# A change to a kernel

A Trainium2 kernel in raw Bass. Each change is traced through the code before it is run; then its result is given, and at the end why.

## The inputs

From the reference program:

~~~python
kernel_name = 'mk_xattn_ffn_d2_seqx_r4_e7d21c'
~~~

The reference program's inputs, by name, type and shape:

~~~text
x: float32 [4, 1024, 256]
ctx_1024: float32 [4, 154, 256]
mask_Bx1x1xS2_ik0: int32 [4, 1, 1, 154]
L0_xattn_W: float32 [256, 512]
L0_xattn_b: float32 [256]
L0_ffn_Wg: float32 [8, 256]
L0_ffn_W1: float32 [8, 512, 256]
L0_ffn_W2: float32 [8, 256, 512]
L0_ffn_W3: float32 [8, 512, 256]
L1_xattn_W_out: float32 [256, 256]
L1_ffn_w_gate: float32 [768, 256]
L1_ffn_w_up: float32 [768, 256]
L1_ffn_w_down: float32 [256, 768]
~~~

## The kernel

This version passes the check below. Parts that the changes do not touch are left out, as marked.

~~~python
from contextlib import ExitStack
import numpy as np
# ... lines 3 to 8 stand in the diff
I16 = mybir.dt.int16
U16 = mybir.dt.uint16
ALU = mybir.AluOpType
ACT = mybir.ActivationFunctionType
AX = mybir.AxisListType
P = 128
B, L, D = 4, 1024, 256
N = B * L
NT = N // P
BT = L // P
DC = D // P
S2 = 154
SR = S2 - P
E, CAP, H = 8, 512, 512
HC = H // P
CT = CAP // P
SEG = P // E
ROW = D + E
HEADS, HD = 16, 16
HI = 768
HIC = HI // P
QB = 32
EPS = 1e-5
STEP = 4
NS = NT // STEP
C_ID, C_BLK, C_TRI = 0, P, 2 * P
# ... lines 35 to 40 left out
C_ONE = C_TILE + 2 * P
# ... lines 42 to 62 left out
class Chain:
    def __init__(self, eng, sem):
        self.eng, self.sem, self.n = eng, sem, 0
    def step(self, ins):
        ins.then_inc(self.sem, 1)
        self.n += 1
    def wait(self):
        self.eng.wait_ge(self.sem, self.n)
    def link(self, ins):
        self.step(ins)
        self.wait()
# ... lines 74 to 101 left out
def build(nc, a, out, dump=None):
    with ExitStack() as ctx:
        def sem(name):
            return ctx.enter_context(nc.semaphore(name))
        def sb(stack, name, shape, dt=F32):
            return stack.enter_context(nc.sbuf_tensor(name, shape, dt))
# ... lines 108 to 113 left out
        def global_max(dve, ch, n, turned, at):
            ch.link(dve.tensor_reduce(amax[:], am[:, 0:n], AX.X, ALU.max))
            dve.wait_ge(turned, at + 1)
            ch.link(dve.tensor_reduce(am1[:], bank[3][0:1, 0:P], AX.X, ALU.max))
        def spread_max(pe, chain, turned, first):
            pe.wait_ge(chain, first)
            pe.transpose(bank[3][0:1, 0:P], amax[:], ident).then_inc(turned, 1)
            pe.wait_ge(chain, first + 1)
            pe.matmul(bank[3][:, 512:513], ones[0:1, :], am1[:], start=True, stop=True).then_inc(turned, 1)
        cst = sb(ctx, "cst", [P, C_END])
        ident = cst[:, C_ID:C_ID + P]
        ones = cst[:, C_ONE:C_ONE + P]
        x1 = sb(ctx, "x1", [P, NT, D])
        stats = sb(ctx, "stats", [P, NT, 6])
        mean = sb(ctx, "mean", [P, NT])
        rstd = sb(ctx, "rstd", [P, NT])
# ... lines 130 to 141 left out
        xr = sb(resid, "xr", [P, NT, D])
# ... lines 143 to 147 left out
        scores = sb(l0, "scores", [P, NT, E])
        with ExitStack() as st:
            wx2T = sb(st, "wx2T", [P, DC, D])
            b_bc = sb(st, "b_bc", [P, D])
            ctx_lo = sb(st, "ctx_lo", [P, B, D])
            ctx_hi = sb(st, "ctx_hi", [SR, B, D])
# ... lines 154 to 162 left out
                def _(sp):
                    sp.dma_start(cst[:], a["cst"]).then_inc(cst_in, 16)
                    for b in range(B):
                        sp.dma_start(xr[:, b * BT:(b + 1) * BT, :],
                                     tiles(a["x"])[:, b * BT:(b + 1) * BT, :]).then_inc(x_in[b], 16)
# ... lines 168 to 219 left out
                def _(pool):
                    for b in range(B):
                        pool.wait_ge(x_in[b], 16)
                        pool.wait_ge(bias_bc, b + 1)
                        t = slice(b * BT, (b + 1) * BT)
                        pool.tensor_tensor(x1[:, t, :], xr[:, t, :],
                                           bias[:, b:b + 1, :].broadcast_to([P, BT, D]), ALU.add).then_inc(x1_pre, 1)
        b_xn, b_t, b_xnT, b_mm, b_x1, b_st = (sem(n) for n in ("b_xn", "b_t", "b_xnT", "b_mm", "b_x1", "b_st"))
        b_dve, b_root, b_var = sem("b_dve"), sem("b_root"), sem("b_var")
        with nc.Block() as block:
# ... lines 230 to 252 left out
            def _(pe):
                pe.sem_inc(b_t, 2)
                def turned(s, i):
                    pe.wait_ge(b_xn, s * STEP + STEP)
                    pe.wait_ge(b_xnT, s + 1)
                    for k in range(STEP):
                        for c in range(DC):
                            mm = pe.transpose(bank[i][:, (k * DC + c) * P:(k * DC + c + 1) * P],
                                              xn[i][:, k, c * P:(c + 1) * P], ident)
                    mm.then_inc(b_t, 1)
# ... lines 263 to 285 left out
        with nc.Block() as block:
# ... lines 287 to 315 left out
            def _(pe):
                pe.sem_inc(c_t, 2)
                def turned(s, i):
                    pe.wait_ge(c_xn, s * STEP + STEP)
                    pe.wait_ge(c_xnT, s + 1)
                    for k in range(STEP):
                        for c in range(DC):
                            mm = pe.transpose(bank[i][:, (k * DC + c) * P:(k * DC + c + 1) * P],
                                              xn[i][:, k, c * P:(c + 1) * P], ident)
                    mm.then_inc(c_t, 1)
# ... lines 326 to 335 left out
            def _(act):
                act.sem_inc(c_xnT, 2)
                def copied(s, i):
                    act.wait_ge(c_t, s + 3)
                    act.copy(xnT[i][:].rearrange("p k c t -> p (k c t)"), bank[i][:, :]).then_inc(c_xnT, 1)
                act.preload_act_table(ACT.Exp)
                paired(act, NS, copied)
# ... lines 343 to 455 left out
                def _(act):
                    act.wait_ge(d_dve, 12)
                    act.activation(v[:], sg[:], ACT.Exp, bias=negmax).then_inc(d_act, 1)
# ... lines 459 to 493 left out
        with ExitStack() as st:
# ... lines 495 to 509 left out
            with nc.Block() as block:
                @block.sync
                def _(sp):
                    def weights(e, i):
                        sp.wait_ge(e_y, e + 1)
                        sp.dma_start(w1[i][:], a["w1T"][bass.ds(e, 1)].rearrange("o (c p) h -> p (o c) h", p=P)).then_inc(e_w[i], 16)
                        sp.dma_start(w3[i][:], a["w3T"][bass.ds(e, 1)].rearrange("o (c p) h -> p (o c) h", p=P)).then_inc(e_w[i], 16)
                        sp.dma_start(w2[i][:], a["w2T"][bass.ds(e, 1)].rearrange("o (c p) d -> p (o c) d", p=P)).then_inc(e_w[i], 16)
                    paired(sp, E, weights)
# ... lines 519 to 559 left out
                def _(act):
                    act.sem_inc(e_xc, 1)
                    def copied(e, i):
                        act.wait_ge(e_xT, e + 3)
                        act.copy(xgT[i][:].rearrange("p c t -> p (c t)"), bank[0][:, :]).then_inc(e_xc, 1)
# ... lines 565 to 573 left out
                def _(pe):
                    pe.sem_inc(e_xT, 2)
                    pe.sem_inc(e_y, 2)
                    def turned(e, i):
# ... lines 578 to 602 left out
        with ExitStack() as st:
# ... lines 604 to 608 left out
            f_in = [sem(f"f_in{b}") for b in range(B)]
            f_w, f_dve, f_st, f_root, f_var, f_wq, f_wt = (sem(n) for n in ("f_w", "f_dve", "f_st", "f_root", "f_var", "f_wq", "f_wt"))
            wblk = wn[:].rearrange("p (n q) -> p n q", q=QB)
            with nc.Block() as block:
                @block.sync
                def _(sp):
                    for b in range(B):
                        t = slice(b * BT, (b + 1) * BT)
                        sp.dma_start(xr[:, t, :], tiles(x2_dram)[:, t, :]).then_inc(f_in[b], 16)
                @block.scalar
                def _(act):
                    at = 0
# ... lines 621 to 628 left out
                def _(dve):
                    ch = Chain(dve, f_dve)
                    dve.wait_ge(f_w, 48)
                    ch.link(dve.tensor_reduce(wmax[:], wblk, AX.X, ALU.max, apply_absolute_value=True))
                    ch.link(dve.tensor_scalar(wmax[:], wmax[:], 1.0 / 7, 1e-12, ALU.mult, ALU.max))
                    ch.link(dve.reciprocal(winv[:], wmax[:]))
                    ch.link(dve.tensor_tensor(wi[:].rearrange("p (n q) -> p n q", q=QB), wblk,
                                              winv[:].unsqueeze(2).broadcast_to([P, NW // QB, QB]), ALU.mult))
                    dve.tensor_tensor(wblk, wi[:].rearrange("p (n q) -> p n q", q=QB),
                                      wmax[:].unsqueeze(2).broadcast_to([P, NW // QB, QB]), ALU.mult).then_inc(f_wq, 1)
                    for b in range(B):
                        dve.wait_ge(f_in[b], 16)
                        with dve.Fori(b * BT, (b + 1) * BT, 1) as t:
                            dve.bn_stats(stats[:, t, :], xr[:, t, :]).then_inc(f_st, 1)
                    dve.wait_ge(f_st, NT)
                    norm_variance(dve, ch, stats, mean[:], var[:], tmp[:])
                    dve.engine_nop().then_inc(f_var, 1)
                    dve.wait_ge(f_root, 1)
                    norm_rstd(dve, ch, root[:], var[:], rstd[:], tmp[:])
                    for i, wT in enumerate((wupT, wgateT)):
# ... lines 649 to 653 left out
                        dve.tensor_copy(wdownT[:, g * 3:g * 3 + 3, :], bank[g][:, 0:3 * D].rearrange("p (c d) -> p c d", c=3)).then_inc(f_dve, 1)
                @block.tensor
                def _(pe):
                    pe.wait_ge(f_wq, 1)
                    for i in range(2):
                        for c in range(DC):
                            for n in range(HIC):
                                w = wn[:, i * HIC * D + n * D + c * P:i * HIC * D + n * D + (c + 1) * P]
                                mm = pe.transpose(bank[i * DC + c][:, n * P:(n + 1) * P], w, ident)
                            mm.then_inc(f_wt, 1)
                    pe.wait_ge(f_dve, 18)
                    for g in range(2):
                        for c in range(3):
                            for n in range(DC):
                                at = 2 * HIC * D + n * HI + (g * 3 + c) * P
                                mm = pe.transpose(bank[g][:, c * D + n * P:c * D + (n + 1) * P], wn[:, at:at + P], ident)
                        mm.then_inc(f_wt, 1)
        if dump == 2:
            return finish(nc, out, xr, sem)
# ... lines 673 to 681 stand in the diff
            mk_lo, mk_rr, mk_hi = sb(st, "mk_lo", [P, B], I32), sb(st, "mk_rr", [RR, B], I32), sb(st, "mk_hi", [SR, B], I32)
            va_lo, va_rr, va_hi = sb(st, "va_lo", [P, B]), sb(st, "va_rr", [RR, B]), sb(st, "va_hi", [SR, B])
# ... lines 684 to 717 stand in the diff
                    sp.dma_start(ctx_lo[:], a["ctx"][:, 0:P, :].rearrange("b s d -> s b d")).then_inc(g_in, 16)
                    sp.dma_start(ctx_hi[:], a["ctx"][:, P:S2, :].rearrange("b s d -> s b d")).then_inc(g_in, 16)
                    sp.dma_start(woT[:], a["woT"].rearrange("(c p) e -> p c e", p=P)).then_inc(g_in, 16)
                    sp.dma_start(tailones[:], a["tail"]).then_inc(g_in, 16)
                    sp.dma_start(mk_lo[:], a["maskT"][0:P, :]).then_inc(g_mk, 16)
# ... lines 723 to 763 stand in the diff
                        ch.link(dve.tensor_tensor(bi[:], va[:], anyv[0:n, :], ALU.subtract))
# ... lines 765 to 962 stand in the diff
        MAGIC = 1.5 * 2.0 ** 23
        xqT = x1[:].rearrange("p t d -> p (t d)").rearrange("p (c t) -> p c t", c=DC)
        with ExitStack() as st:
            xn = [sb(st, f"hxn{i}", [P, STEP, D]) for i in range(2)]
            h_x3, h_dve, h_st, h_var, h_root, h_xn, h_am, h_pe, h_xq, h_t, h_xqT = (
                sem("h_" + n) for n in "x3 dve st var root xn am pe xq t xqT".split())
            with nc.Block() as block:
                @block.sync
                def _(sp):
                    for b in range(B):
                        t = slice(b * BT, (b + 1) * BT)
                        sp.dma_start(tiles(x3_dram)[:, t, :], xr[:, t, :]).then_inc(h_x3, 16)
                    sp.wait_ge(h_x3, 16 * B)
                @block.vector
                def _(dve):
                    ch = Chain(dve, h_dve)
                    with dve.Fori(0, NT, 1) as t:
                        dve.bn_stats(stats[:, t, :], xr[:, t, :]).then_inc(h_st, 1)
                    dve.wait_ge(h_st, NT)
                    norm_variance(dve, ch, stats, mean[:], var[:], tmp[:])
                    dve.engine_nop().then_inc(h_var, 1)
                    dve.wait_ge(h_root, 1)
                    norm_rstd(dve, ch, root[:], var[:], rstd[:], tmp[:])
                    def normed(s, i):
                        for k in range(STEP):
                            t = s * STEP + k
                            dve.tensor_scalar(xn[i][:, k, :], xr[:, t, :], mean[:, bass.ds(t, 1)], rstd[:, bass.ds(t, 1)],
                                              ALU.subtract, ALU.mult).then_inc(h_xn, 1)
                    def largest(s, i):
# ... lines 992 to 994 left out
                        dve.tensor_reduce(am[:, bass.ds(s, 1)], xn[i][:], AX.XY, ALU.max,
                                          apply_absolute_value=True).then_inc(h_am, 1)
                    dve.sem_inc(h_am, 2)
# ... lines 998 to 1002 left out
                    ch.link(dve.reciprocal(qs[:, 1:2], qs[:, 0:1]))
                    def quantized(s, i):
# ... lines 1005 to 1007 left out
                        dve.tensor_scalar(xn[i][:], xn[i][:], qs[:, 1:2], MAGIC, ALU.mult, ALU.add).then_inc(h_xq, 1)
                    paired(dve, NS, quantized)
                @block.scalar
                def _(act):
# ... lines 1012 to 1014 left out
                    act.sem_inc(h_xqT, 2)
# ... lines 1016 to 1021 left out
                def _(pe):
                    spread_max(pe, h_dve, h_pe, 13)
                    pe.sem_inc(h_t, 2)
                    def turned(s, i):
# ... lines 1026 to 1041 left out
        for stage, wT in (("up", wupT), ("gate", wgateT)):
            i_mm, i_f, i_am, i_dve, i_pe, i_q = (sem(f"{stage}_" + n) for n in "mm f am dve pe q".split())
            with nc.Block() as block:
                @block.tensor
                def _(pe):
                    pe.sem_inc(i_f, PAIRS)
# ... lines 1048 to 1057 left out
                def _(act):
                    with act.Fori(0, NB_, 1) as s:
                        for j in range(PAIRS):
                            act.wait_ge(i_mm, s * PAIRS + j + 1)
                            act.copy(fb[:, j * 2:j * 2 + 2, bass.ds(s * TB_, TB_)],
                                     bank[j][:].rearrange("p (m t) -> p m t", m=2)).then_inc(i_f, 1)
                @block.vector
                def _(dve):
                    ch = Chain(dve, i_dve)
                    with dve.Fori(0, NB_, 1) as s:
                        for j in range(PAIRS):
                            dve.wait_ge(i_f, s * PAIRS + j + 1 + PAIRS)
                            dve.tensor_reduce(am[:, bass.ds(s * PAIRS + j, 1)], fb[:, j * 2:j * 2 + 2, bass.ds(s * TB_, TB_)],
                                              AX.XY, ALU.max, apply_absolute_value=True).then_inc(i_am, 1)
# ... lines 1072 to 1074 left out
                    at = 2 if stage == "up" else 4
# ... lines 1076 to 1136 left out
                def _(act):
                    act.preload_act_table(ACT.Sigmoid)
                    def sigmoid(n, i):
                        act.wait_ge(k_gq, n + 1)
                        act.wait_ge(k_g, n + 1)
                        act.activation(sg[i], gq[i], ACT.Sigmoid, scale=qs[:, 4:5]).then_inc(k_sg, 1)
                    paired(act, NC, sigmoid)
                @block.tensor
                def _(pe):
                    spread_max(pe, k_dve, k_pe, 1)
                    spread_max(pe, k_dve, k_pe, 1 + 1 + 5 + 1)
        upst.close()
        with ExitStack() as st:
            oi = [sb(st, f"oi{i}", [P, HIC, TB_], I16) for i in range(2)]
            oq = [x1[:].rearrange("p t d -> p (t d)")[:, i * 3072:(i + 1) * 3072].rearrange("p (c t) -> p c t", c=HIC) for i in range(2)]
            x3 = [sb(st, f"x3_{i}", [P, STEP, D]) for i in range(2)]
# ... lines 1153 to 1184 left out
                def _(act):
                    act.sem_inc(m_q, 2)
                    def widened(s, i):
                        act.wait_ge(m_i, s + 1)
                        act.wait_ge(m_mm, s + 1)
                        act.copy(oq[i], oi[i][:]).then_inc(m_q, 1)
                    paired(act, NB_, widened)
# ... lines 1192 to 1208 left out
        def _(sp):
            sp.dma_start(out.rearrange("(t p) d -> p t d", p=P), buf[:]).then_inc(o, 16)
            sp.wait_ge(o, 16)
    return nc
def kernel(x, ctx_1024, mask_Bx1x1xS2_ik0, L0_xattn_W, L0_xattn_b, L0_ffn_Wg, L0_ffn_W1, L0_ffn_W2, L0_ffn_W3,
# ... lines 1214 to 1216 left out
    def turned(w):
        return np.ascontiguousarray(np.swapaxes(np.asarray(w), -1, -2))
# ... lines 1219 to 1238 left out
~~~

## The check

Each version is built for the chip and then run in the instruction-level simulator with its race detector on. The run must end, and the outputs must be finite and agree with the reference within bounds. A version can fail by a data race, a semaphore race, a deadlock, NaN or inf, wrong values, a read of memory that it has not written, or a refusal by the build. The simulator fills memory that was never written with NaN and refuses most reads of bytes that still belong to an earlier tile. The race detector takes semaphore waits and drains, with what follows from them, as order. Queue order serves between TensorE's matmuls and transposes, except in the row-tile case below; on another engine it does not order a compute instruction's write after an earlier compute instruction's read, whatever the distance. It also counts as data races, when nothing orders them, two engines on one PSUM bank and 32-partition quadrant, reads included; two matmuls from different row tiles of one tiling mode into one bank and quadrant; and two Pool instructions in which different Q7 cores both read or both write the same 16 partitions, the cores being counted from each operand's start partition. A wait on an engine's compute instruction covers its earlier compute instructions. Most reads of SBUF or PSUM bytes last written under another tensor's name are refused, padding included.

## Change 1, to the kernel above

~~~diff
--- before.py
+++ after.py
@@ -3,6 +3,7 @@
 import concourse.bass as bass
 from concourse import mybir
 F32 = mybir.dt.float32
+F32R = mybir.dt.float32r
 BF16 = mybir.dt.bfloat16
 I32 = mybir.dt.int32
 U32 = mybir.dt.uint32
@@ -673,9 +674,13 @@
         with ExitStack() as st:
             QT = 4
             QN = QT * P
+            NQ = N // QN
             G, GH = 4, 4
-            HW = 32
             RR = GH * SR
+            SW = 64
+            PR = HEADS // 2
+            MROW = 3 * HD
+            MW = 32
             woT = sb(st, "woT", [P, DC, D])
             ctx_lo = sb(st, "actx_lo", [P, B, D])
             ctx_hi = sb(st, "actx_hi", [SR, B, D])
@@ -684,34 +689,36 @@
             sc_lo, sc_rr = sb(st, "sc_lo", [P, B]), sb(st, "sc_rr", [RR, B])
             bi_lo, bi_rr, bi_hi = sb(st, "bi_lo", [P, B]), sb(st, "bi_rr", [RR, B]), sb(st, "bi_hi", [SR, B])
             anyv = sb(st, "anyv", [P, B])
-            kx_lo = sb(st, "kx_lo", [P, HEADS, HW])
-            kx_hi = sb(st, "kx_hi", [SR, HEADS, HW])
-            K = [sb(st, f"K{i}", [P, G, GH, P]) for i in range(2)]
-            Kr = [sb(st, f"Kr{i}", [P, G, GH, SR]) for i in range(2)]
+            kx = [sb(st, f"kx{n}", [n, HEADS, SW], F32R) for n in (P, SR)]
+            kxb = [sb(st, f"kxb{n}", [n, HEADS, MW], BF16) for n in (P, SR)]
+            K = [sb(st, f"K{i}", [P, PR, 2, P], F32R) for i in range(2)]
+            Kr = [sb(st, f"Kr{i}", [P, PR, RR], F32R) for i in range(2)]
             Kb = [sb(st, f"Kb{i}", [P, G, GH, S2], BF16) for i in range(2)]
-            V = [sb(st, f"V{i}", [P, HEADS, HW]) for i in range(2)]
-            Vr = [sb(st, f"Vr{i}", [RR, G, GH, HW]) for i in range(2)]
-            q = sb(st, "q", [P, QT, HEADS, HW])
-            qb = sb(st, "qb", [P, QT, HEADS, HW], BF16)
+            V = [sb(st, f"V{i}", [P, PR, 2, 2 * HD]) for i in range(2)]
+            Vr = [sb(st, f"Vr{i}", [RR, G, GH, HD]) for i in range(2)]
+            mcol = [sb(st, f"mcol{i}", [P, 4]) for i in range(2)]
+            ones2 = sb(st, "ones2", [P, 2, 2 * HD])
+            tailones = sb(st, "tailones", [RR, GH * HD])
+            q = sb(st, "q", [P, QT, HEADS, HD])
+            qb = sb(st, "qb", [P, QT, HEADS, MW], BF16)
+            qx = sb(st, "qx", [P, QT, HEADS, SW], F32R)
             qTb = sb(st, "qTb", [P, QT, G, P], BF16)
-            qT = sb(st, "qT", [P, G, QT, P])
+            qT = sb(st, "qT", [P, PR, QT, P], F32R)
             pr = [sb(st, f"pr{i}", [P, QN]) for i in range(2)]
-            o_sb = sb(st, "o_sb", [P, G, QN])
-            mcol = [sb(st, f"mcol{i}", [P, 4]) for i in range(2)]
-            rec = sb(st, "rec", [P, HEADS])
-            att = [sb(st, f"att{i}", [P, D]) for i in range(2)]
-            attT = [sb(st, f"attT{i}", [P, DC, P]) for i in range(2)]
-            tailones = sb(st, "tailones", [RR, GH * HD])
+            rec = sb(st, "rec", [P, QN])
+            attT = [sb(st, f"attT{i}", [P, QN]) for i in range(2)]
             identb = sb(st, "identb", [P, P], BF16)
-            g_in, g_dve, g_mk, g_any, g_pool = (sem(n) for n in ("g_in", "g_dve", "g_mk", "g_any", "g_pool"))
-            g_mc = sem("g_mc")
+            identr = sb(st, "identr", [P, P], F32R)
+            g_in, g_dve, g_mk, g_any, g_pool, g_set = (sem(n) for n in ("g_in", "g_dve", "g_mk", "g_any", "g_pool", "g_set"))
+            (g_q, g_qb, g_qx, g_tb, g_qTb, g_mx, g_red, g_tf, g_qTa, g_qTd, g_s, g_p, g_pv, g_n, g_pj, g_x3, g_kx, g_kt,
+             g_K, g_mc, g_done, g_go) = (sem("g_" + n) for n in (
+                "q qb qx tb qTb mx red tf qTa qTd s p pv n pj x3 kx kt K mc done go".split()))
             g_vr = [sem(f"g_vr{i}") for i in range(2)]
-            (g_kx, g_kt, g_K, g_v, g_q, g_qb, g_qTb, g_tb, g_mx, g_red, g_tf, g_qT, g_s, g_p, g_pv, g_o, g_ot, g_att,
-             g_at, g_attT, g_pj, g_x3, g_done) = (sem("g_" + n + "_n") for n in (
-                "kx kt K v q qb qTb tb mx red tf qT s p pv o ot att at attT pj x3 done".split()))
             TB, MX, SP_, OO = bank
             half = 512
             units = G * (GH + 1)
+            NKX, NKE = 12, 16
+            MAX_AT = 4
             with nc.Block() as block:
                 @block.sync
                 def _(sp):
@@ -723,41 +730,19 @@
                     sp.dma_start(mk_hi[:], a["maskT"][P:S2, :]).then_inc(g_mk, 16)
                     for h in range(GH):
                         sp.dma_start(mk_rr[h * SR:(h + 1) * SR, :], a["maskT"][P:S2, :]).then_inc(g_mk, 16)
-                    sp.wait_ge(g_pool, 14)
-                    with sp.Fori(0, B // 2, 1) as i:
-                        for b in range(2):
-                            sp.wait_ge(g_done, i * 2 + (b + 1))
-                            for h in range(GH):
-                                sp.dma_start(Vr[b][h * SR:(h + 1) * SR, :, h, 0:HD],
-                                             a["ctx"][bass.ds(i * 2 + b, 1), P:S2, :].rearrange("o s (g h d) -> (o s) g h d", g=G, h=GH)[:, :, h, :]
-                                             ).then_inc(g_vr[b], 16)
+                    sp.wait_ge(g_in, 64)
                 @block.gpsimd
                 def _(pool):
-                    def put(ins):
-                        ins.then_inc(g_pool, 1)
-                    for i in range(2):
-                        put(pool.memset(K[i][:], 0.0))
-                        put(pool.memset(Kr[i][:], 0.0))
-                        put(pool.memset(Kb[i][:], 0.0))
-                        put(pool.memset(V[i][:], 1.0))
-                        put(pool.memset(Vr[i][:], 0.0))
-                        put(pool.memset(kx_lo[:] if i == 0 else kx_hi[:], 0.0))
-                        put(pool.memset(q[:], 0.0) if i == 0 else pool.memset(qb[:], 0.0))
+                    for t in (*K, *Kr, *Kb, *V, *kx, *kxb, qx, qb, ones2):
+                        pool.memset(t[:].bitcast(F32) if t.dtype == F32R else t[:], 0.0).then_inc(g_pool, 1)
                 @block.vector
                 def _(dve):
                     ch = Chain(dve, g_dve)
-                    dve.wait_ge(g_pool, 14)
-                    ch.step(dve.memset(kx_lo[:, :, HD:HD + 1], 1.0))
-                    ch.step(dve.memset(kx_hi[:, :, HD:HD + 1], 1.0))
-                    ch.step(dve.memset(qb[:, :, :, HD + 1:HD + 2], 1.0))
-                    ch.step(dve.tensor_copy(identb[:], ident))
-                    dve.wait_ge(g_in, 64)
-                    for i in range(2):
-                        ch.step(dve.tensor_copy(Vr[i][:, :, :, HD:HW],
-                                                tailones[:].unsqueeze(1).broadcast_to([RR, G, GH * HD]).rearrange("r g (h d) -> r g h d", h=GH)))
                     dve.wait_ge(g_mk, 16 * 6)
                     for m, va in ((mk_lo, va_lo), (mk_hi, va_hi), (mk_rr, va_rr)):
                         ch.step(dve.tensor_scalar(va[:], m[:], 0.0, None, ALU.not_equal))
+                    ch.step(dve.tensor_copy(identb[:], ident))
+                    ch.step(dve.tensor_copy(identr[:], ident))
                     dve.wait_ge(g_any, 1)
                     ch.link(dve.tensor_scalar(anyv[:], TB[:, 0:B], 0.0, None, ALU.is_gt))
                     for va, bi, n in ((va_lo, bi_lo, P), (va_hi, bi_hi, SR), (va_rr, bi_rr, RR)):
@@ -765,198 +750,284 @@
                         ch.link(dve.tensor_scalar(bi[:], bi[:], 1e20, None, ALU.mult))
                     for va, s_ in ((va_lo, sc_lo), (va_rr, sc_rr)):
                         ch.link(dve.tensor_scalar(s_[:], va[:], 1.0 / 16, None, ALU.mult))
-                    dve.sem_inc(g_done, 2)
-                    def keys(b, i):
-                        dve.tensor_copy(kx_lo[:, :, 0:HD], ctx_lo[:, bass.ds(b, 1), :].rearrange("p o (h d) -> p (o h) d", d=HD)).then_inc(g_kx, 1)
-                        dve.tensor_copy(kx_hi[:, :, 0:HD], ctx_hi[:, bass.ds(b, 1), :].rearrange("p o (h d) -> p (o h) d", d=HD)).then_inc(g_kx, 1)
-                        dve.tensor_copy(kx_lo[:, :, HD + 1:HD + 2], bi_lo[:, bass.ds(b, 1)].unsqueeze(1).broadcast_to([P, HEADS, 1])).then_inc(g_kx, 1)
-                        dve.tensor_copy(kx_hi[:, :, HD + 1:HD + 2], bi_hi[:, bass.ds(b, 1)].unsqueeze(1).broadcast_to([SR, HEADS, 1])).then_inc(g_kx, 1)
-                        dve.tensor_copy(V[i][:, :, 0:HD], ctx_lo[:, bass.ds(b, 1), :].rearrange("p o (h d) -> p (o h) d", d=HD)).then_inc(g_v, 1)
+                    dve.wait_ge(g_pool, 15)
+                    for t in kx:
+                        ch.step(dve.tensor_copy(t[:, :, MROW:MROW + 1], ones[0:t.shape[0], 0:HEADS].unsqueeze(2)))
+                    ch.step(dve.memset(qb[:, :, :, HD:HD + 1], 1.0))
+                    for h in range(2):
+                        ch.step(dve.memset(ones2[:, h, h * HD:(h + 1) * HD], 1.0))
+                    ch.wait()
+                @block.tensor
+                def _(pe):
+                    pe.wait_ge(g_dve, 3)
+                    pe.matmul(TB[:, 0:B], ones, va_lo[:], start=True, stop=False)
+                    pe.matmul(TB[:, 0:B], ones[0:SR, :], va_hi[:], start=False, stop=True).then_inc(g_any, 1)
+            def blocks(eng, first, key_prep, body):
+                first()
+                with eng.Fori(0, B // 2, 1) as i:
+                    for b in range(2):
+                        bb = i * 2 + b
+                        for r in range(2):
+                            s = bb * 2 + r
+                            body(s, b, r, s + 1 if (b, r) != (1, 1) else i * -4 + 4)
+                            if r == 0:
+                                key_prep(bb + 1, 1 - b, bb + 1 if b == 0 else i * -2 + 2)
+            with nc.Block() as block:
+                @block.sync
+                def _(sp):
+                    def tails(b, i, at):
+                        sp.wait_ge(g_done, b + 1)
+                        for h in range(GH):
+                            sp.dma_start(Vr[i][h * SR:(h + 1) * SR, :, h, :],
+                                         a["ctx"][bass.ds(at, 1), P:S2, :].rearrange("o s (g h d) -> (o s) g h d", g=G, h=GH)[:, :, h, :]
+                                         ).then_inc(g_vr[i], 16)
+                    blocks(sp, lambda: tails(0, 0, 0), tails, lambda s, b, r, nx: None)
+                    sp.wait_ge(g_vr[0], 16 * GH * 3)
+                    sp.wait_ge(g_vr[1], 16 * GH * 2)
+                @block.gpsimd
+                def _(pool):
+                    def keys(b, i, at):
+                        pool.wait_ge(g_kt, b + 1)
+                        pool.wait_ge(g_done, b + 1)
+                        pool.sem_inc(g_go, 1)
+                        for n, (c, bi) in enumerate(((ctx_lo, bi_lo), (ctx_hi, bi_hi))):
+                            k = c[:, bass.ds(at, 1), :].rearrange("p o (h d) -> p (o h) d", d=HD)
+                            pool.tensor_copy(kx[n][:, :, 0:HD], k).then_inc(g_kx, 1)
+                            pool.tensor_copy(kx[n][:, :, HD:2 * HD], k).then_inc(g_kx, 1)
+                            pool.tensor_copy(kxb[n][:, :, 0:HD], k).then_inc(g_kx, 1)
+                            pool.tensor_copy(kxb[n][:, :, HD:HD + 1], bi[:, bass.ds(at, 1)].unsqueeze(1).broadcast_to([bi.shape[0], HEADS, 1])).then_inc(g_kx, 1)
+                            pool.wait_ge(g_kx, b * NKX + n * 5 + 1)
+                            pool.sem_inc(g_go, 1)
+                            pool.tensor_tensor(kx[n][:, :, 2 * HD:3 * HD], k, kx[n][:, :, 0:HD].bitcast(F32), ALU.subtract).then_inc(g_kx, 1)
+                        for h in range(2):
+                            pool.tensor_copy(V[i][:, :, h, h * HD:(h + 1) * HD],
+                                             ctx_lo[:, bass.ds(at, 1), :].rearrange("p o (n h d) -> p (o n) h d", h=2, d=HD)[:, :, h, :]).then_inc(g_kx, 1)
+                    def split(n):
+                        pool.wait_ge(g_q, n * QT + QT)
+                        pool.sem_inc(g_go, 1)
+                        pool.tensor_copy(qb[:, :, :, 0:HD], q[:]).then_inc(g_qb, 1)
+                        pool.tensor_copy(qx[:, :, :, 0:HD], q[:]).then_inc(g_qx, 1)
+                        pool.tensor_copy(qx[:, :, :, 2 * HD:3 * HD], q[:]).then_inc(g_qx, 1)
+                        pool.wait_ge(g_qx, n * 3 + 2)
+                        pool.sem_inc(g_go, 1)
+                        pool.tensor_tensor(qx[:, :, :, HD:2 * HD], q[:], qx[:, :, :, 0:HD].bitcast(F32), ALU.subtract).then_inc(g_qx, 1)
+                    def first():
+                        keys(0, 0, 0)
+                        split(0)
+                    def body(s, b, r, nx):
+                        pool.wait_ge(g_tf, s * QT + QT)
+                        split(s + 1)
+                    blocks(pool, first, keys, body)
+                @block.vector
+                def _(dve):
+                    def keys(b, i, at):
                         for n, col in enumerate((sc_lo, bi_lo, sc_rr, bi_rr)):
                             rows = P if n < 2 else RR
-                            dve.tensor_copy(mcol[i][0:rows, n:n + 1], col[:, bass.ds(b, 1)]).then_inc(g_mc, 1)
-                        dve.wait_ge(g_kt, b + 1)
+                            dve.wait_ge(g_done, b + 1)
+                            dve.tensor_copy(mcol[i][0:rows, n:n + 1], col[:, bass.ds(at, 1)]).then_inc(g_mc, 1)
+                        dve.wait_ge(g_kt, b + 2)
+                        for t, src in enumerate((TB, MX)):
+                            src = src[:].rearrange("p (n s) -> p n s", n=4)
+                            for h in range(2):
+                                rows = slice(h * SW, (h + 1) * SW)
+                                dve.tensor_copy(K[i][rows, 4 * t:4 * t + 4, h, :], src[rows, :, 0:P]).then_inc(g_K, 1)
+                                for o in range(2):
+                                    at_ = (o * 2 + h) * SR
+                                    dve.tensor_copy(Kr[i][rows, :, :].rearrange("p (t n o) r -> p t n o r", t=2, o=2)[:, t, :, o, at_:at_ + SR],
+                                                    src[rows, :, :].rearrange("p (n o) s -> p n o s", o=2)[:, :, o, P:S2]).then_inc(g_K, 1)
                         for h in range(GH):
-                            r = slice(h * HW, (h + 1) * HW)
-                            src = TB[r, :].rearrange("p (g s) -> p g s", g=G)[:, :, 0:S2]
-                            dve.tensor_copy(K[i][r, :, h, :], src[:, :, 0:P]).then_inc(g_K, 1)
-                            dve.tensor_copy(Kr[i][r, :, h, :], src[:, :, P:S2]).then_inc(g_K, 1)
-                            dve.tensor_copy(Kb[i][r, :, h, :], src).then_inc(g_K, 1)
-                    def queries(s):
-                        dve.wait_ge(g_tf, s * 2 + 1)
+                            rows = slice(h * MW, (h + 1) * MW)
+                            dve.tensor_copy(Kb[i][rows, :, h, :], SP_[rows, 0:G * S2 // 2].bitcast(BF16).rearrange("p (g s) -> p g s", g=G)).then_inc(g_K, 1)
+                    def queries(n, at):
+                        dve.wait_ge(g_qb, n + 1)
+                        dve.wait_ge(g_qx, n * 3 + 1)
                         for k in range(QT):
-                            t = s * QT + k
-                            dve.tensor_scalar(q[:, k, :, 0:HD], xr[:, bass.ds(t, 1), :].rearrange("p o (h d) -> p (o h) d", d=HD),
+                            t = at * QT + k
+                            dve.tensor_scalar(q[:, k, :, :], xr[:, bass.ds(t, 1), :].rearrange("p o (h d) -> p (o h) d", d=HD),
                                               mean[:, bass.ds(t, 1)], rstd[:, bass.ds(t, 1)], ALU.subtract, ALU.mult).then_inc(g_q, 1)
-                    def maxima(s):
+                    def maximum(n, m):
+                        dve.wait_ge(g_mx, n * 16 + m + 1)
+                        k, g = m // G, m % G
+                        dve.tensor_reduce(qx[:, k, g * GH:(g + 1) * GH, MROW].rearrange("p (u h) -> p u h", u=2),
+                                          MX[:].rearrange("p (u x) -> p u x", u=2)[:, :, 0:2 * S2].rearrange("p u (h s) -> p u h s", h=2),
+                                          AX.X, ALU.max, negate=True).then_inc(g_red, 1)
+                    def turned(n):
+                        dve.wait_ge(g_tf, n * QT + QT)
+                        dve.tensor_copy(qT[:, :, QT - 1, :], TB[:].rearrange("p (n t) -> p n t", n=PR)).then_inc(g_qTd, 1)
+                    def divided(s, h):
+                        dve.wait_ge(g_pv, s * units + (h + 1) * (units // 2) + 2)
+                        dve.reciprocal(rec[:], OO[:, half:2 * half]).then_inc(g_n, 1)
+                        dve.wait_ge(g_n, s * 4 + h * 2 + 2)
+                        dve.tensor_tensor(attT[h][:], OO[:, 0:half], rec[:], ALU.mult).then_inc(g_n, 1)
+                    def first():
+                        dve.sem_inc(g_red, 1)
+                        dve.sem_inc(g_n, 1)
+                        dve.sem_inc(g_x3, 1)
+                        dve.sem_inc(g_qb, 1)
+                        dve.sem_inc(g_qx, 1)
                         for k in range(QT):
-                            for g in range(G):
-                                for u in range(2):
-                                    n = (k * G + g) * 2 + u
-                                    dve.wait_ge(g_mx, s * 32 + n + 1)
-                                    dve.tensor_reduce(q[:, k, g * GH + u * 2:g * GH + u * 2 + 2, HD],
-                                                      MX[:, u * half:u * half + 2 * S2].rearrange("p (h s) -> p h s", h=2),
-                                                      AX.X, ALU.max, negate=True).then_inc(g_red, 1)
-                    def turned(s):
-                        for f in range(2):
-                            dve.wait_ge(g_tf, s * 2 + f + 2)
-                            dve.tensor_copy(qT[:, :, f * 2:f * 2 + 2, :], TB[:].rearrange("p (k g t) -> p g k t", k=2, g=G)).then_inc(g_qT, 1)
-                    def output(s):
-                        for k in range(QT):
-                            n = s * QT + k
-                            dve.wait_ge(g_ot, n + 1)
-                            o = OO[:, half:2 * half].rearrange("p (h w) -> p h w", w=HW)
-                            dve.reciprocal(rec[:], o[:, :, HD]).then_inc(g_att, 1)
-                            dve.wait_ge(g_att, n * 2 + 1)
-                            dve.tensor_tensor(att[k % 2][:].rearrange("p (h d) -> p h d", d=HD), o[:, :, 0:HD],
-                                              rec[:].unsqueeze(2).broadcast_to([P, HEADS, HD]), ALU.mult).then_inc(g_att, 1)
-                            dve.wait_ge(g_pj, n + 1)
-                            x = xr[:, bass.ds(n, 1), :].rearrange("p o d -> p (o d)")
-                            dve.tensor_tensor(x, x, TB[:, half:half + D], ALU.add).then_inc(g_x3, 1)
-                    dve.sem_inc(g_tf, 1)
-                    with dve.Fori(0, B // 2, 1) as i:
-                        for b in range(2):
-                            dve.wait_ge(g_done, i * 2 + (b + 1))
-                            keys(i * 2 + b, b)
-                            for r in range(2):
-                                s = (i * 2 + b) * 2 + r
-                                queries(s)
-                                maxima(s)
-                                turned(s)
-                                output(s)
+                            dve.tensor_scalar(q[:, k, :, :], xr[:, k, :].rearrange("p (h d) -> p h d", d=HD),
+                                              mean[:, k:k + 1], rstd[:, k:k + 1], ALU.subtract, ALU.mult).then_inc(g_q, 1)
+                        keys(0, 0, 0)
+                        for m in range(16):
+                            maximum(0, m)
+                        turned(0)
+                    def body(s, b, r, nx):
+                        n = s + 1
+                        dve.wait_ge(g_x3, s + 1)
+                        queries(n, nx)
+                        done = units // 2 - MAX_AT
+                        for m in range(done):
+                            maximum(n, m)
+                        divided(s, 0)
+                        for m in range(done, 16):
+                            maximum(n, m)
+                        divided(s, 1)
+                        turned(n)
+                        dve.wait_ge(g_pj, s + 1)
+                        x = xr[:, bass.ds(s * QT, QT), :]
+                        dve.tensor_tensor(x, x, OO[:].rearrange("p (k d) -> p k d", k=QT), ALU.add).then_inc(g_x3, 1)
+                    blocks(dve, first, keys, body)
                 @block.scalar
                 def _(act):
                     act.preload_act_table(ACT.Exp)
-                    def cast(s):
-                        act.wait_ge(g_q, s * QT + QT)
-                        act.copy(qb[:, :, :, 0:HD], q[:, :, :, 0:HD]).then_inc(g_qb, 1)
-                        act.wait_ge(g_tb, s + 1)
+                    def cast(n):
+                        act.wait_ge(g_tb, n + 1)
                         act.copy(qTb[:].rearrange("p k g t -> p (k g t)"), TB[:].bitcast(BF16)).then_inc(g_qTb, 1)
-                    def weights(s, b):
+                    def turned(n):
+                        for f in range(QT - 1):
+                            act.wait_ge(g_tf, n * QT + f + 1)
+                            act.copy(qT[:, :, f, :], (MX, TB)[f % 2][:].rearrange("p (n t) -> p n t", n=PR)).then_inc(g_qTa, 1)
+                    def first():
+                        act.sem_inc(g_p, 2)
+                        cast(0)
+                        turned(0)
+                    def body(s, b, r, nx):
+                        if r == 0:
+                            act.wait_ge(g_mc, s * 2 + 4)
                         for n in range(units):
-                            g, h = n // (GH + 1), n % (GH + 1)
+                            h = n % (GH + 1)
                             act.wait_ge(g_s, s * units + n + 1)
                             act.wait_ge(g_pv, s * units + n + 1)
                             rows, at = (P, 0) if h < GH else (RR, 2)
                             act.activation(pr[n % 2][0:rows, :], SP_[0:rows, (n % 2) * half:(n % 2 + 1) * half], ACT.Exp,
                                            bias=mcol[b][0:rows, at + 1:at + 2], scale=mcol[b][0:rows, at:at + 1]).then_inc(g_p, 1)
-                            if h == GH:
-                                act.wait_ge(g_pv, s * units + n + 3)
-                                act.copy(o_sb[:, g, :], OO[:, 0:half]).then_inc(g_o, 1)
-                    def back(s):
-                        for k in range(QT):
-                            n = s * QT + k
-                            act.wait_ge(g_at, n + 1)
-                            act.copy(attT[k % 2][:].rearrange("p c t -> p (c t)"), TB[:, 0:D]).then_inc(g_attT, 1)
-                    with act.Fori(0, B // 2, 1) as i:
-                        for b in range(2):
-                            act.wait_ge(g_mc, i * 8 + b * 4 + 4)
-                            for r in range(2):
-                                s = (i * 2 + b) * 2 + r
-                                cast(s)
-                                weights(s, b)
-                                back(s)
+                            if n == 1:
+                                cast(s + 1)
+                        turned(s + 1)
+                    blocks(act, first, lambda b, i, at: None, body)
                 @block.tensor
                 def _(pe):
-                    pe.wait_ge(g_dve, 9)
-                    pe.matmul(TB[:, 0:B], ones, va_lo[:], start=True, stop=False)
-                    pe.matmul(TB[:, 0:B], ones[0:SR, :], va_hi[:], start=False, stop=True).then_inc(g_any, 1)
-                    pe.sem_inc(g_pv, 2)
-                    def keys(b, i):
-                        pe.wait_ge(g_kx, b * 4 + 4)
+                    def keys(b, i, at):
+                        pe.wait_ge(g_kx, b * NKX + NKX)
+                        for n in range(PR):
+                            dst = (TB, MX)[n // 4][:].bitcast(F32R)[:, (n % 4) * 256:(n % 4) * 256 + S2]
+                            two = [t[:, 2 * n:2 * n + 2, :].rearrange("p h w -> p (h w)") for t in kx]
+                            pe.transpose(dst[:, 0:P], two[0], identr[:])
+                            pe.transpose(dst[:, P:S2], two[1], identr[0:SR, 0:SR])
                         for g in range(G):
-                            pe.transpose(TB[:, g * 256:g * 256 + P], kx_lo[:, g * GH:(g + 1) * GH, :].rearrange("p h w -> p (h w)"), ident)
-                            mm = pe.transpose(TB[:, g * 256 + P:g * 256 + S2], kx_hi[:, g * GH:(g + 1) * GH, :].rearrange("p h w -> p (h w)"),
-                                              ident[0:SR, 0:SR])
+                            dst = SP_[:, g * S2 // 2:(g + 1) * S2 // 2].bitcast(BF16)
+                            four = [t[:, g * GH:(g + 1) * GH, :].rearrange("p h w -> p (h w)") for t in kxb]
+                            pe.transpose(dst[:, 0:P], four[0], identb[:])
+                            mm = pe.transpose(dst[:, P:S2], four[1], identb[0:SR, 0:SR])
                         mm.then_inc(g_kt, 1)
-                    def scores(s, i):
-                        pe.wait_ge(g_qb, s + 1)
+                    def turn_bf16(n):
+                        pe.wait_ge(g_qb, n + 2)
                         for k in range(QT):
                             for g in range(G):
                                 mm = pe.transpose(TB[:].bitcast(BF16)[:, (k * G + g) * P:(k * G + g + 1) * P],
                                                   qb[:, k, g * GH:(g + 1) * GH, :].rearrange("p h w -> p (h w)"), identb[:])
                         mm.then_inc(g_tb, 1)
-                        pe.wait_ge(g_qTb, s + 1)
-                        for k in range(QT):
-                            for g in range(G):
-                                for u in range(2):
-                                    n = (k * G + g) * 2 + u
-                                    pe.wait_ge(g_red, s * 32 + n + 1)
-                                    pe.matmul(MX[:, u * half:u * half + 2 * S2], qTb[:, k, g, :],
-                                              Kb[i][:, g, u * 2:u * 2 + 2, :].rearrange("p h s -> p (h s)"),
-                                              start=True, stop=True).then_inc(g_mx, 1)
-                    def turned(s):
-                        pe.wait_ge(g_red, s * 32 + 34)
-                        for f in range(2):
-                            if f:
-                                pe.wait_ge(g_qT, s * 2 + 1)
-                            for k in range(2):
-                                for g in range(G):
-                                    mm = pe.transpose(TB[:, (k * G + g) * P:(k * G + g + 1) * P],
-                                                      q[:, f * 2 + k, g * GH:(g + 1) * GH, :].rearrange("p h w -> p (h w)"), ident)
+                    def maximum(n, i, m):
+                        k, g = m // G, m % G
+                        if m == 0:
+                            pe.wait_ge(g_qTb, n + 1)
+                        pe.wait_ge(g_red, n * 16 + m + 1)
+                        for u in range(2):
+                            mm = pe.matmul(MX[:, u * half:u * half + 2 * S2], qTb[:, k, g, :],
+                                           Kb[i][:, g, u * 2:u * 2 + 2, :].rearrange("p h s -> p (h s)"), start=True, stop=True)
+                        mm.then_inc(g_mx, 1)
+                    def turn(n):
+                        pe.wait_ge(g_qx, n * 3 + 4)
+                        pe.wait_ge(g_red, n * 16 + 17)
+                        for f in range(QT):
+                            if f >= 2:
+                                pe.wait_ge(g_qTa, n * 3 + f - 1)
+                            for m in range(PR):
+                                mm = pe.transpose((MX, TB)[f % 2][:].bitcast(F32R)[:, m * P:(m + 1) * P],
+                                                  qx[:, f, 2 * m:2 * m + 2, :].rearrange("p h w -> p (h w)"), identr[:])
                             mm.then_inc(g_tf, 1)
-                        pe.wait_ge(g_qT, s * 2 + 2)
-                    def attend(s, i):
+                    def first():
+                        pe.sem_inc(g_kt, 1)
+                        pe.sem_inc(g_done, 2)
+                        pe.sem_inc(g_pv, 2)
+                        keys(0, 0, 0)
+                        pe.wait_ge(g_K, NKE)
+                        turn_bf16(0)
+                        for m in range(16):
+                            maximum(0, 0, m)
+                        turn(0)
+                    def body(s, b, r, nx):
                         def score(n):
                             g, h = n // (GH + 1), n % (GH + 1)
-                            if n >= 2:
-                                pe.wait_ge(g_p, s * units + n - 1)
+                            pe.wait_ge(g_p, s * units + n + 1)
                             dst = SP_[:, (n % 2) * half:(n % 2 + 1) * half]
-                            moving = qT[:, g, :, :].rearrange("p k t -> p (k t)")
                             if h < GH:
-                                mm = pe.matmul(dst, K[i][:, g, h, :], moving, start=True, stop=True)
+                                at = g * GH + h
+                                mm = pe.matmul(dst, K[b][:, at // 2, at % 2, :], qT[:, at // 2, :, :].rearrange("p k t -> p (k t)"),
+                                               start=True, stop=True)
                             else:
-                                mm = pe.matmul(dst[0:RR, :], Kr[i][:, g, :, :].rearrange("p h s -> p (h s)"), moving, start=True, stop=True)
+                                for o in range(2):
+                                    mm = pe.matmul(dst[0:RR, :], Kr[b][:, 2 * g + o, :], qT[:, 2 * g + o, :, :].rearrange("p k t -> p (k t)"),
+                                                   start=(o == 0), stop=(o == 1))
                             mm.then_inc(g_s, 1)
                         def values(n):
                             g, h = n // (GH + 1), n % (GH + 1)
-                            pe.wait_ge(g_p, s * units + n + 1)
-                            if h == 0:
-                                pe.wait_ge(g_o, s * G + g + 1)
+                            pe.wait_ge(g_p, s * units + n + 3)
+                            if n == 0:
+                                pe.wait_ge(g_x3, s + 1)
+                            if n % (units // 2) == 0:
+                                pe.wait_ge(g_n, s * 4 + n // (units // 2) * 2 + 1)
                             if h < GH:
-                                mm = pe.matmul(OO[h * HW:(h + 1) * HW, 0:half], V[i][:, g * GH + h, :], pr[n % 2][:, :],
-                                               start=True, stop=False, skip_group_check=True)
+                                at = g * GH + h
+                                rows = slice(at % 8 // 2 * 32, at % 8 // 2 * 32 + 32)
+                                for o, w in enumerate((V[b][:, at // 2, at % 2, :], ones2[:, at % 2, :])):
+                                    mm = pe.matmul(OO[rows, o * half:(o + 1) * half], w, pr[n % 2][:, :], start=(at % 2 == 0), stop=False,
+                                                   skip_group_check=True)
                             else:
-                                mm = pe.matmul(OO[:, 0:half], Vr[i][:, g, :, :].rearrange("r h w -> r (h w)"), pr[n % 2][0:RR, :],
-                                               start=False, stop=True, skip_group_check=True)
+                                rows = slice(g % 2 * 64, g % 2 * 64 + 64)
+                                for o, w in enumerate((Vr[b][:, g, :, :].rearrange("r h d -> r (h d)"), tailones[:])):
+                                    mm = pe.matmul(OO[rows, o * half:(o + 1) * half], w, pr[n % 2][0:RR, :], start=False, stop=True,
+                                                   skip_group_check=True)
                             mm.then_inc(g_pv, 1)
+                        pe.wait_ge(g_qTa, s * 3 + 3)
+                        pe.wait_ge(g_qTd, s + 1)
+                        if r == 0:
+                            pe.wait_ge(g_vr[b], s * 16 - 32 * b + 64)
                         score(0)
                         for n in range(units):
+                            if n == 1:
+                                turn_bf16(s + 1)
                             if n + 1 < units:
                                 score(n + 1)
+                            if n >= MAX_AT:
+                                maximum(s + 1, b if r == 0 else 1 - b, n - MAX_AT)
                             values(n)
-                    def project(s):
-                        pe.wait_ge(g_o, s * G + G + 1)
+                        turn(s + 1)
+                        pe.wait_ge(g_n, s * 4 + 5)
                         for k in range(QT):
-                            n = s * QT + k
-                            for g in range(G):
-                                mm = pe.transpose(OO[:, half + g * P:half + (g + 1) * P], o_sb[:, g, k * P:(k + 1) * P], ident)
-                            mm.then_inc(g_ot, 1)
-                            pe.wait_ge(g_att, n * 2 + 2)
                             for c in range(DC):
-                                mm = pe.transpose(TB[:, c * P:(c + 1) * P], att[k % 2][:, c * P:(c + 1) * P], ident)
-                            mm.then_inc(g_at, 1)
-                            pe.wait_ge(g_attT, n + 1)
-                            for c in range(DC):
-                                mm = pe.matmul(TB[:, half:half + D], attT[k % 2][:, c, :], woT[:, c, :], start=(c == 0), stop=(c == DC - 1))
-                            mm.then_inc(g_pj, 1)
-                            pe.wait_ge(g_x3, n + 1)
-                    pe.sem_inc(g_red, 2)
-                    pe.sem_inc(g_o, 1)
-                    with pe.Fori(0, B // 2, 1) as i:
-                        for b in range(2):
-                            bb = i * 2 + b
-                            keys(bb, b)
-                            pe.wait_ge(g_K, bb * 12 + 12)
-                            pe.wait_ge(g_v, bb + 1)
-                            pe.wait_ge(g_vr[b], i * 64 + 64)
-                            for r in range(2):
-                                s = bb * 2 + r
-                                scores(s, b)
-                                turned(s)
-                                attend(s, b)
-                                project(s)
+                                mm = pe.matmul(OO[:, k * D:(k + 1) * D], attT[c][:, k * P:(k + 1) * P], woT[:, c, :],
+                                               start=(c == 0), stop=(c == DC - 1))
+                        mm.then_inc(g_pj, 1)
+                        if r == 1:
                             pe.sem_inc(g_done, 1)
+                    def next_keys(b, i, at):
+                        pe.wait_ge(g_qTa, b * 6)
+                        pe.wait_ge(g_qTd, b * 2)
+                        keys(b, i, at)
+                        pe.wait_ge(g_K, b * NKE + NKE)
+                    blocks(pe, first, next_keys, body)
         if dump == 3:
             return finish(nc, out, xr, sem)
         QMAX = 32767.0
~~~

### Trace

1. Hunks in order.
   - (a) Import `F32R`.
   - (b) New constants `NQ`, `SW = 64`, `PR = 8`, `MROW = 48`, `MW = 32`; `HW` goes.
   - (c) Buffers: `kx`, `kxb`, `K`, `Kr`, `V`, `Vr`, `ones2`, `q`, `qx`, `qT`, `rec`, `attT` and `identr` are new or reshaped. `Vr` goes from [RR, G, GH, 32] to [RR, G, GH, 16]. New semaphores arrive, and `NKX = 12`, `NKE = 16`, `MAX_AT = 4`.
   - (d) Set-up block: the tail DMAs leave it, Pool's memset list is rewritten, and Vector's constant writes change.
   - (e) A helper `blocks` and a second Block with new loops for Sync, Pool, Vector, Scalar and Tensor over banks TB, MX, SP_, OO.

2. Loop helper. `s = bb * 2 + r`, and the next query is `s + 1` or `i * -4 + 4`. For i=0 and s=3 it gives 4, which is right. For i=1 and s=7 it gives 0, a dummy. Keys at b=1 use `i * -2 + 2`: 2, then 0. Every engine goes through the same eight bodies, empty for Sync, and all but Scalar have five key preparations, so the counts can be compared.

3. Pool set-up count. `(*K, *Kr, *Kb, *V, *kx, *kxb, qx, qb, ones2)` is 6*2+3 = 15, matching `wait_ge(g_pool, 15)`. `pe.wait_ge(g_dve, 3)` follows the three `va` steps, which now come first. Both close.

4. Keys. Each n does 5 increments of `g_kx`, plus two for V: 12 = NKX. The wait `b * NKX + n * 5 + 1` passes after the rounded copy, before the subtraction reads it. `g_kt` starts at 1, so Pool's `b + 1` means the previous transposes have read `kx`, and Vector's `b + 2` means this batch is turned. Vector's K copies number 2*2*3 + 4 = 16 = NKE. Closed.

5. Key placement. A pair n takes rows 0..63 and 64..127 of a bank. `at_ = (o * 2 + h) * SR` puts head 2n+h at its place in the group, and `Kr` is 4*26 = 104 columns. The unused columns come from the memset of `Kr`. In SP_, four groups of 77 fp32 words end at 308, inside one bank, and the bf16 pairs fall on whole words. The Trainium skill says such pairs land at their own addresses. Closed.

6. Query split. `g_qx` starts at 1 and gains 3 per n. The wait `n * 3 + 2` passes after the first copy, and `n * 3 + 4` is the full set. Vector's `queries(n)` waits `n * 3 + 1` and `g_qb >= n + 1`, so `q` has been read by `split(n-1)`. Pool's `split(s+1)` waits `g_tf` s*4+4, by which time `turn(s)` has read `qx`. The extra initial increments by Vector precede its `g_q` increments, for which Pool waits. Closed.

7. Is there a deadlock between maxima and division? units = 4*5 = 20. Vector does maxima 0..5, then waits `g_pv` s*20+12. Tensor issues maximum 5 at n=9, then values(9), giving 2+10 = 12. At n=10 it issues maximum 6, needing `g_red` 16n+7 (present: 1+6), and values(10) waits `g_n` s*4+3, which `divided(s, 0)` supplies. The second half waits s*20+22, reached after values(19). No cycle.

8. Banks. TB: `turn_bf16(s+1)` at n=1 follows the waits on `g_qTa` s*3+3 and `g_qTd` s+1, and `turn` at f=1 follows `g_qTb`. MX: `turn` waits `g_red` n*16+17, and f=2 waits for the copy of f=0. SP_: score(n) waits `g_p` s*20+n+1, so activation n-2 has finished. OO: values(0) waits `g_x3` s+1 and `g_n` s*4+1. At middle s=4 these are 5 and 17, with 1+4 and 1+16 present. Closed.

9. `pe.sem_inc(g_done, 1)` follows matmuls without a completion wait. Can it release V, Vr or mcol too soon? Tensor has waited `g_n` s*4+5, which follows `divided(s, 1)`, which waited for every value matmul. The only later matmuls read `attT` and `woT`. `g_vr` at s=0 needs 64; at s=2, b=1 it needs 32-32+64 = 64; at s=4 it needs 128. All agree with four DMAs of 16 each. Closed.

10. Accumulation groups. Heads 0 and 1 share rows 0..31, with start on the even head; heads 2 and 3 take rows 32..63; tail g=0 adds onto rows 0..63 with `start=False`. `V` has zeros in its other 16 columns from its memset, and `ones2` likewise. The `has_written` bits were set by the preceding heads, so the tail adds. Right in form, if the stationary operands hold defined data.

11. Who writes the bytes of the tail operand? The read is `Vr[b][:, g, :, :].rearrange("r h d -> r (h d)")`, all 104 partitions by 64 columns. The writes are
   `sp.dma_start(Vr[i][h * SR:(h + 1) * SR, :, h, :], ...)`.
   For h=0 they cover partitions 0..25, columns 0..15 of every group; for h=1 partitions 26..51, columns 16..31; for h=2 and h=3 likewise. Only the block diagonal is filled. On partition 0, columns 16..63 of each group, 48 of 64, receive nothing.

12. Is there another writer? The old code had `put(pool.memset(Vr[i][:], 0.0))`. The new tuple of step 3 holds `*V` but no `*Vr`, and its count of 15 is exhausted without it. The old Vector copy of `tailones` into `Vr` is also removed. Sync's set-up loads fill `ctx_lo`, `ctx_hi`, `woT`, `tailones` and the masks. Pool's `keys` writes `kx`, `kxb` and `V`; Vector's writes `mcol`, `K`, `Kr` and `Kb`. Nothing gives `Vr` zeros, and no earlier stage could write under this new tensor's name.

13. First use: s=0, b=0, n=4, h=GH, g=0. After `g_vr[0]` reaches 64, values(4) loads `Vr[0][:, 0]`. Its off-diagonal bytes are either never written (NaN) or still carry data of tensors of earlier, closed stacks. Either way the read is at fault, and probabilities in `pr` do not mask it, since every row feeds every column. This happens on every schedule.

14. Remaining: space. `qx` adds 16 KiB, `qT` 8, `kx` 4, `Kr` about 3, while `o_sb` gives back 8 and `q` 4. `C_END` and other resident buffers are left out, so the total cannot be formed. The F32R operands are copied or bitcast consistently, and `negate=True` maximum into F32R is no sum.

15. Weighing. Semaphore counts and bank hand-offs agree. The certain fault is the tail value matrix, whose off-diagonal blocks lost their memset. It is met at the fifth value matmul of the first block. A refusal for space is possible only from unseen sizes. The forecast is a read of unwritten or stale bytes of `Vr[0]`.

Verdict before the run: it reads memory that it has not written, or goes out of bounds (chance of passing: 3 in 100).

### Result

The version read memory that it had not written, or went out of bounds.

~~~text
RuntimeError: Attempt to read data for sbuf tensor Vr0 (id: 108) accessed memory that's potentially conflicting with
  - yw1 (line 108, 
~~~

## Trying a fix

Steps 11 to 13 found this. The message's Vr0 is `Vr[0]`, 104 partitions by 64 columns per group; yw1 is an earlier tensor holding the unfilled off-diagonal bytes, and line 108 belongs to its entry. Pool's memset tuple must include `*Vr`, so Vector must wait for 17 increments.

~~~diff
--- before.py
+++ after.py
@@ -734,5 +734,5 @@
                 @block.gpsimd
                 def _(pool):
-                    for t in (*K, *Kr, *Kb, *V, *kx, *kxb, qx, qb, ones2):
+                    for t in (*K, *Kr, *Kb, *V, *Vr, *kx, *kxb, qx, qb, ones2):
                         pool.memset(t[:].bitcast(F32) if t.dtype == F32R else t[:], 0.0).then_inc(g_pool, 1)
                 @block.vector
@@ -751,5 +751,5 @@
                     for va, s_ in ((va_lo, sc_lo), (va_rr, sc_rr)):
                         ch.link(dve.tensor_scalar(s_[:], va[:], 1.0 / 16, None, ALU.mult))
-                    dve.wait_ge(g_pool, 15)
+                    dve.wait_ge(g_pool, 17)
                     for t in kx:
                         ch.step(dve.tensor_copy(t[:, :, MROW:MROW + 1], ones[0:t.shape[0], 0:HEADS].unsqueeze(2)))
~~~

Both `Vr` buffers become zero before the second Block's tail DMAs write their diagonal blocks, and the count 7*2+3 = 17 matches the new wait. The Block boundary keeps the DMAs behind the memsets. Space is unchanged. The main risk is a second fault later in the new pipeline that the first hid, such as a race over a bank or a rounded operand outside the bounds; the traced counts agree, so passing is likelier than not. Chance of passing: 77 in 100.

The patched version passed the check.

The pass confirms that zeros in `Vr` close the refusal; the patched version was not run on a chip. It cures the fault and gives up nothing of the change. Vector's wait for 17 is needed, because a wait for 15 would leave the last two memsets of the tuple unwaited. A memset of both `Vr` buffers on Vector, before its closing `ch.wait()`, would be another place.

## Why change 1 failed

The check's rule decides: most reads of bytes last written under another tensor's name are refused, and this one was. Before the change, `put(pool.memset(Vr[i][:], 0.0))` wrote both buffers whole.

A chip would be harmed too. The tail matmul contracts over all 104 rows, so whatever lies off the diagonal is added, weighted by other heads' probabilities, to each head's output. What values a chip would give is not run.

The trace in hindsight. The forecast was right. Steps 11 to 13 decided it. One number is false. Step 15 says "the fifth value matmul": each `values` call issues two matmuls, so units 0 to 3 issue eight and the first read of `Vr[0]` is the ninth. Step 13 left open whether the bytes were NaN or stale; the message points to stale ones. The space question of step 14 rested on left-out sizes; the build got past it. The pass of the patched version agrees with the closed counts of steps 4 to 9 in the simulator; the count of 15 in step 3 matched its tuple, but the tuple was short of two tensors.

To carry over. When a change rewrites the list of tensors that a memset loop clears, go through every tensor of the old list and compare the extent each operand reads with the extent its remaining writers fill, above all for block-diagonal operands.
